# A change to a kernel

A Trainium2 kernel in Tile. Each change is traced through the code before it is run; then its result is given, and at the end why.

## The inputs

From the reference program:

~~~python
kernel_name = 'mk_seq_preln_d1_jaxref_r4_9ed6d1'
_drawn_inputs = setup_inputs
def setup_inputs(seed: int=0):
    np.random.seed(seed)
    _w = jnp.asarray
    def _L0_attn_setup():
        import jax, jax.numpy as jnp
        import numpy as np
        DIM = 256
        HEADS = 16
        DIM_HEAD = 64
        DIM_INNER = HEADS * DIM_HEAD
        def rms_norm(x, gamma):
            eps = 1e-12
            norm = jnp.maximum(jnp.linalg.norm(x, axis=-1, keepdims=True), eps)
            return x / norm * x.shape[-1] ** 0.5 * (gamma + 1.0)
        key = jax.random.key(seed)
        k1, k2, k3 = jax.random.split(key, 3)
        x = jax.random.normal(k1, (2, 512, DIM), dtype=jnp.float32)
        gamma = jnp.zeros((DIM,), dtype=jnp.float32)
        w_qkv = jax.random.normal(k2, (DIM, DIM_INNER * 3), dtype=jnp.float32) * DIM ** (-0.5)
        w_out = jax.random.normal(k3, (DIM_INNER, DIM), dtype=jnp.float32) * DIM_INNER ** (-0.5)
        return {'x': x, 'gamma': gamma, 'w_qkv': w_qkv, 'w_out': w_out}
    _L0_attn_in = _L0_attn_setup()
    def _L0_ffn_setup():
        import jax, jax.numpy as jnp
        import numpy as np
        NUM_EXPERTS = 8
        TOP_K = 2
        key = jax.random.key(seed)
        ks = jax.random.split(key, 4)
        B, S, H, F = (4, 1024, 256, 1024)
        x = jax.random.normal(ks[0], (B, S, H), dtype=jnp.float32)
        router_w = jax.random.normal(ks[1], (H, NUM_EXPERTS), dtype=jnp.float32) * 0.02
        w1 = jax.random.normal(ks[2], (H, F), dtype=jnp.float32) * 0.02
        b1 = jnp.zeros((F,), dtype=jnp.float32)
        w2 = jax.random.normal(ks[3], (F, H), dtype=jnp.float32) * 0.02
        b2 = jnp.zeros((H,), dtype=jnp.float32)
        return {'x': x, 'router_w': router_w, 'w1': w1, 'b1': b1, 'w2': w2, 'b2': b2}
    _L0_ffn_in = _L0_ffn_setup()
    _d = {'L0_attn_x': _L0_attn_in['x'], 'L0_attn_gamma': _L0_attn_in['gamma'], 'L0_attn_w_qkv': _L0_attn_in['w_qkv'], 'L0_attn_w_out': _L0_attn_in['w_out'], 'L0_ffn_router_w': _L0_ffn_in['router_w'], 'L0_ffn_w1': _L0_ffn_in['w1'], 'L0_ffn_b1': _L0_ffn_in['b1'], 'L0_ffn_w2': _L0_ffn_in['w2'], 'L0_ffn_b2': _L0_ffn_in['b2']}
    _x0 = _d['L0_attn_x']
    _d['L0_attn_x'] = jax.random.normal(jax.random.fold_in(jax.random.key(seed), 1), (8, 512, 256), dtype=_x0.dtype)
    del _x0
    return _d
def setup_inputs(seed=0):
    import zlib
    import numpy as np
    out = dict(_drawn_inputs(seed))
    spreads = {'L0_attn_gamma': (0.0, 0.416), 'L0_ffn_b1': (0.0, 0.1), 'L0_ffn_b2': (0.0, 0.1)}
    factors = {'L0_ffn_router_w': 8.0}
    for name, (base, spread) in spreads.items():
        noise = np.random.default_rng([zlib.crc32(name.encode()), seed]).standard_normal(out[name].shape)
        drawn = base * np.exp(spread * noise) if base else spread * noise
        out[name] = jnp.asarray(drawn.astype(out[name].dtype))
    for name, factor in factors.items():
        out[name] = (out[name] * factor).astype(out[name].dtype)
    return out
~~~

## The kernel

This version passes the check below.

~~~python
from contextlib import ExitStack
from math import log
import concourse.bass as bass
import concourse.tile as tile
from concourse import mybir
from concourse.bass import ts
from concourse.masks import make_identity
from concourse._compat import with_exitstack
F32 = mybir.dt.float32
F32R = mybir.dt.float32r
F16 = mybir.dt.float16
BF16 = mybir.dt.bfloat16
U32 = mybir.dt.uint32
AF = mybir.ActivationFunctionType
ALU = mybir.AluOpType
AX = mybir.AxisListType
PSUM = bass.MemoryType.PSUM
DRAM = bass.MemoryType.DRAM
HEADS = 16
DH = 64
LN_EPS = 1e-5
NORM_EPS = 1e-12
P = 128
LAG = 6
RING = 2
VW = 130
WARM = 54, 12, 8
EARLY = 6
HLB, HTB = 5, 7
SB = 4
XB = 4
class Ordered:
    def __init__(self, tc, engine, on=False):
        self.tc, self.engine, self.on, self.last = tc, engine, on, None
    def __getattr__(self, name):
        method = getattr(self.engine, name)
        def issue(*args, **kw):
            i = method(*args, **kw)
            if self.on:
                if self.last is not None:
                    self.tc.add_manual_dep(
                        i.ins, self.last.name,
                        mybir.DependencyInfo(
                            mybir.DependencyClass.NoSync, mybir.DependencyReason.DATA
                        ),
                        reason="order",
                    )
            self.last = i.ins
            return i
        return issue
class Core:
    def __init__(self, tc):
        nc = tc.nc
        self.tensor = Ordered(tc, nc.tensor, True)
        self.vector, self.scalar = Ordered(tc, nc.vector), Ordered(tc, nc.scalar)
        self.gpsimd, self.sync = Ordered(tc, nc.gpsimd), Ordered(tc, nc.sync)
    def keep_order(self, on):
        for e in (self.vector, self.scalar, self.gpsimd, self.sync):
            e.on = on
@with_exitstack
def preln_block(
    ctx: ExitStack,
    tc: tile.TileContext,
    x: bass.AP,
    gamma: bass.AP,
    w_qkv: bass.AP,
    w_out: bass.AP,
    router_w: bass.AP,
    w1: bass.AP,
    b1: bass.AP,
    w2: bass.AP,
    b2: bass.AP,
    out: bass.AP,
):
    nc = Core(tc)
    nc.keep_order(True)
    B, S, D = x.shape
    INNER = HEADS * DH
    NE = router_w.shape[1]
    NF = w1.shape[1] // P
    NT = S // P
    NC = D // P
    NP = HEADS // 2
    NTA = B * NT
    const = ctx.enter_context(tc.tile_pool(name="const", bufs=1))
    stat = ctx.enter_context(tc.tile_pool(name="stat", bufs=1))
    tiny = ctx.enter_context(tc.tile_pool(name="tiny", bufs=3))
    stage = ctx.enter_context(tc.tile_pool(name="stage", bufs=SB))
    dram = ctx.enter_context(tc.tile_pool(name="dram", bufs=1, space=DRAM))
    xr = x.rearrange("b (t p) d -> b p t d", p=P)
    outr = out.rearrange("b (t p) d -> b p t d", p=P)
    xs = {}
    def load_x(b, queues=(nc.sync,)):
        xs[b] = const.tile([P, NT, D], F32, tag="x", name=f"x{b}", bufs=XB)
        for i, q in enumerate(queues):
            rows = ts(i, NT // len(queues))
            q.dma_start(out=xs[b][:, rows, :], in_=xr[b][:, rows, :])
    def staged(name, src, eng, shape=(NC, 512)):
        t = stage.tile([P, *shape], F32, tag="stage", name=name)
        eng.dma_start(out=t, in_=src)
        return t
    wqkv_r = w_qkv.rearrange("(c p) f -> p c f", p=P)
    load_x(0, (nc.sync, nc.scalar))
    gam = const.tile([P, NC], F32, name="gam")
    nc.sync.dma_start(out=gam, in_=gamma.rearrange("(c p) -> p c", p=P))
    raw = {}
    for name, off, eng in (
        ("q0", 0, nc.scalar), ("k0", INNER, nc.sync), ("v0", 2 * INNER, nc.sync),
        ("v1", 2 * INNER + 512, nc.sync),
    ):
        t = staged(f"w_{name}", wqkv_r[:, :, off : off + 512], eng)
        raw[name] = [t[:, c, :] for c in range(NC)]
    w_r = const.tile([P, NC, NE], F32, name="w_r")
    b_1 = const.tile([P, NF], F32, name="b_1")
    b_2 = const.tile([P, D], F32, name="b_2")
    def load_small():
        nc.sync.dma_start(out=w_r, in_=router_w.rearrange("(c p) e -> p c e", p=P))
        nc.sync.dma_start(out=b_1, in_=b1.rearrange("(c p) -> p c", p=P))
        nc.sync.dma_start(out=b_2, in_=b2.partition_broadcast(P))
    ident = const.tile([P, P], F32, name="ident")
    make_identity(tc.nc, ident)
    halves = const.tile([P, 2, NT], F32, name="halves")
    nc.vector.memset(halves[:, 0, :], -0.5)
    nc.vector.memset(halves[:, 1, :], 0.5)
    ones = const.tile([P, P], F32, name="ones")
    nc.vector.memset(ones, 1.0)
    gam1 = const.tile([P, NC], F32, name="gam1")
    first = const.tile([P, 1], F32, name="first")
    nc.scalar.activation(first, ones[:, 0:1], AF.Exp)
    wqk = [const.tile([P, NC, 2, INNER], F16, name=f"wqk{i}") for i in range(2)]
    wr = const.tile([P, NC, 2 * NE], F16, name="wr")
    w1s = const.tile([P, 2, NC, NF * P], F16, name="w1s")
    w2s = const.tile([P, 2, NF, D], F16, name="w2s")
    def split(hi, lo, src, f, eng=nc.scalar):
        if eng is nc.scalar:
            eng.activation(hi, src, AF.Copy, scale=f)
        else:
            eng.tensor_scalar(hi, src, f, None, ALU.mult)
        return lambda: nc.vector.scalar_tensor_tensor(lo, src, f, hi, ALU.mult, ALU.subtract)
    sums = {}
    def square(name, col, src, scale=1.0):
        pool, what = (hl_p, "hT") if name in ("qk0", "v") else (stage, "stage")
        junk = pool.tile([P, 1024], BF16, tag=what, name="junk", bufs=HTB if what == "hT" else SB)
        nc.scalar.activation(
            junk[:, 0 : src.shape[-1]], src, AF.Square, scale=scale,
            accum_out=sums[name][:, col[0], col[1] : col[1] + 1],
        )
    def new_sums(name, k, m):
        sums[name] = stat.tile([P, k, m], F32, name=f"sums_{name}")
    def total(name):
        _, k, m = sums[name].shape
        pn = bank("pn")
        nc.tensor.matmul(
            pn[:, 0 : k * m], ones, sums[name].rearrange("p k m -> p (k m)"), start=True, stop=True
        )
        return pn[:, 0 : k * m].rearrange("p (k m) -> p k m", m=m), [
            pn[:, 128 * i : 128 * i + k] for i in range(1, 4)
        ]
    def added(pn):
        nc.vector.tensor_reduce(pn[1][0], pn[0], AX.X, ALU.add)
        return pn[1][0]
    def powers(name, pn):
        v, (n, u, s) = nc.vector, pn[1]
        u, s = u.bitcast(U32), s.bitcast(U32)
        v.tensor_scalar(n, n, 1e-30, 1e36, ALU.max, ALU.min)
        v.tensor_scalar(u, n.bitcast(U32), 23, None, ALU.logical_shift_right)
        v.tensor_scalar(u, u, 3, None, ALU.add)
        v.tensor_scalar(u, u, 1, None, ALU.logical_shift_right)
        v.tensor_scalar(s, u, -1, 202, ALU.mult, ALU.add)
        out = stat.tile([P, n.shape[1]], U32, name=f"s_{name}")
        v.tensor_scalar(out, s, 23, None, ALU.logical_shift_left)
        return out.bitcast(F32), u, s
    def inverses(name, u, s):
        v = nc.vector
        v.tensor_scalar(s, u, 52, None, ALU.add)
        si = stat.tile(list(u.shape), U32, name=f"si_{name}")
        v.tensor_scalar(si, s, 23, None, ALU.logical_shift_left)
        return si.bitcast(F32)
    factors = {}
    def with_gamma(name, s):
        f = stat.tile([P, 2, NC], F32, name=f"f_{name}")
        for i in range(2):
            nc.vector.tensor_scalar(f[:, i, :], gam1, s[:, i : i + 1], None, ALU.mult)
        return f
    def find_qk(half, n2):
        v = nc.vector
        added(n2)
        s, u, z = powers(f"qk{half}", n2)
        factors["qk", half] = with_gamma(f"qk{half}", s)
        def rest():
            ab = stat.tile([P, 2], U32, name=f"ab_{half}")
            w = stat.tile([P, 1], U32, name=f"w_{half}")
            v.tensor_copy(w, u[:, 1:2])
            v.tensor_tensor(z[:, 0:1], u[:, 0:1], w, ALU.add)
            v.tensor_scalar(z[:, 0:1], z[:, 0:1], 101, 254, ALU.add, ALU.min)
            v.tensor_scalar(w, z[:, 0:1], 1, None, ALU.logical_shift_right)
            v.tensor_tensor(u[:, 0:1], z[:, 0:1], w, ALU.subtract)
            v.tensor_scalar(ab[:, 0:1], u[:, 0:1], 23, None, ALU.logical_shift_left)
            v.tensor_scalar(ab[:, 1:2], w, 23, None, ALU.logical_shift_left)
            factors["out", half] = ab.bitcast(F32)
        return rest
    def find_v(n2):
        added(n2)
        s, u, z = powers("v", n2)
        factors["v"] = with_gamma("v", s)
        factors["1/v"] = inverses("v", u, z)
    def find_o(n2):
        added(n2)
        factors["o"], u, z = powers("o", n2)
        si = inverses("o", u, z)
        f = stat.tile([P, 2], F32, name="f_o")
        nc.vector.tensor_tensor(f, si[:, 0:2], factors["1/v"], ALU.mult)
        factors["1/ov"], factors["1/r"] = f, si[:, 2:3]
    def find_w(n2):
        v = nc.vector
        m = added(n2)
        b2 = stat.tile([P, 1], F32, name="b2_w")
        v.tensor_scalar(m, m, 1e34, None, ALU.min)
        v.tensor_scalar(b2, m[:, 1:2], 2.0, None, ALU.mult)
        v.scalar_tensor_tensor(m[:, 1:2], m[:, 0:1], 512.0, b2, ALU.mult, ALU.add)
        s, u, z = powers("w", n2)
        si = inverses("w", u, z)
        f = stat.tile([P, 1], F32, name="f_w")
        v.tensor_tensor(f, si[:, 1:2], si[:, 2:3], ALU.mult)
        factors["w1"], factors["1/w1"] = s[:, 0:1], si[:, 0:1]
        factors["h"], factors["w2"], factors["1/hw2"] = s[:, 1:2], s[:, 2:3], f
    x2d = [dram.tile([P, NT, D], F32, tag=f"x2_{b}", name=f"x2_{b}") for b in range(B - XB)]
    comb = stat.tile([P, B, NT], F32, name="comb")
    with ExitStack() as att:
        work = att.enter_context(tc.tile_pool(name="work", bufs=1))
        e_p = att.enter_context(tc.tile_pool(name="e", bufs=4))
        hl_p = att.enter_context(tc.tile_pool(name="hl", bufs=HLB))
        o_p = att.enter_context(tc.tile_pool(name="o", bufs=2))
        ps_s = att.enter_context(tc.tile_pool(name="ps_s", bufs=2, space=PSUM))
        ps_o = att.enter_context(tc.tile_pool(name="ps_o", bufs=1, space=PSUM))
        ps_m = att.enter_context(tc.tile_pool(name="ps_m", bufs=3, space=PSUM))
        QK = [
            [work.tile([P, 2, S], F16, tag=f"{n}{r}", name=f"{n}{r}") for n in ("QT", "KT")]
            for r in range(RING)
        ]
        VT = [work.tile([P, HEADS, VW], F16, tag=f"VT{r}", name=f"VT{r}") for r in range(NT)]
        for name, off in (("q1", 512), ("k1", INNER + 512)):
            raw[name] = []
            for c in range(NC):
                t = work.tile([P, 512], F32, tag="OT", name=f"w_{name}", bufs=8)
                nc.sync.dma_start(out=t, in_=wqkv_r[:, c, off : off + 512])
                raw[name].append(t)
        for b in range(1, XB):
            load_x(b)
        wv = [work.tile([P, NC, INNER], F16, name=f"wv{i}") for i in range(2)]
        wo = [work.tile([P, NP, D], F16, name=f"wo{i}") for i in range(2)]
        xnT, O, OT, po, hT = {}, {}, {}, {}, {}
        made = {}
        def done(*what):
            made[what] = made.get(what, 0) + 1
        def need(n, *what):
            assert made.get(what, 0) == n, (what, made.get(what))
        def bank(name):
            return ps_m.tile([P, S], F32, tag="pm", name=name)
        def part_qk(n, half, c, cols=slice(0, 512), eng=nc.scalar):
            i = "qk".index(n)
            hi, lo = (w[:, c, i, ts(half, 512)][:, cols] for w in wqk)
            src = raw[f"{n}{half}"][c][:, cols]
            for p in range(cols.start // P, cols.stop // P):
                done("wqk", NP // 2 * half + p)
            return split(hi, lo, src, factors["qk", half][:, i, c : c + 1], eng)
        def squares(name, i, key):
            for c in range(NC):
                square(name, (i, c), raw[key][c], gam1[:, c : c + 1])
        def find(fn, *args):
            pn = total(args[-1])
            return None, lambda: fn(*args[:-1], pn)
        def find_rest(fn, *args):
            pn = total(args[-1])
            return None, lambda: fn(*args[:-1], pn)()
        def split_qk1(n, c):
            part_qk(n, 1, c)()
        def split_wv(c, j):
            cols = ts(j, 512)
            f = factors["v"][:, j, c : c + 1]
            split(wv[0][:, c, cols], wv[1][:, c, cols], raw[f"v{j}"][c], f)()
            done("wv", j)
        raw_o = {}
        def load_wo(j):
            wo_r = w_out.rearrange("(c p) d -> p c d", p=P)
            raw_o[j] = staged(f"w_o{j}", wo_r[:, ts(j, 4), :], nc.sync, (4, D))
        def square_wo(j):
            square("o", (j, 0), raw_o[j].rearrange("p c d -> p (c d)"))
        def square_wr():
            square("o", (2, 0), w_r.rearrange("p c e -> p (c e)"))
        def split_wo(k):
            j, c = divmod(k, 2)
            pairs = slice(2 * k, 2 * k + 2)
            split(
                wo[0][:, pairs, :], wo[1][:, pairs, :], raw_o[j][:, 2 * c : 2 * c + 2, :],
                factors["o"][:, j : j + 1],
            )()
            done("wo", j)
        def split_wr():
            split(wr[:, :, 0:NE], wr[:, :, NE : 2 * NE], w_r, factors["o"][:, 2:3])()
            done("wr")
        norm1, norm2 = {}, {}
        def sums1(b, t):
            if b not in norm1:
                norm1[b] = [tiny.tile([P, NT, 2], F32, tag="mv", name="mv")]
            stats = tiny.tile([P, 6], F32, tag="stats", name="stats")
            nc.vector.bn_stats(stats, xs[b][:, t, :])
            nc.vector.bn_aggr(norm1[b][0][:, t, :], stats)
        def scale1(b):
            g = nc.vector if b == 0 else nc.gpsimd
            mv = norm1[b][0]
            both_p = tiny.tile([P, 2, NT], F32, tag="norm", name="norm")
            g.tensor_scalar(both_p[:, 0, :], mv[:, :, 1], LN_EPS, None, ALU.add)
            g.tensor_scalar(both_p[:, 1, :], mv[:, :, 1], float(D), 1e-30, ALU.mult, ALU.max)
            nc.gpsimd.tensor_tensor(both_p, both_p, halves, ALU.pow)
            nm = tiny.tile([P, NT], F32, tag="nm1", name="nm1")
            g.tensor_scalar(nm, mv[:, :, 0], -1.0, None, ALU.mult)
            rstd, norm = both_p[:, 0, :], both_p[:, 1, :]
            g.tensor_tensor(norm, norm, rstd, ALU.mult)
            g.tensor_scalar(norm, norm, NORM_EPS, float(D) ** -0.5, ALU.max, ALU.mult)
            norm1[b] = [nm, None, norm, rstd]
        def scale1_rest(b):
            norm, rstd = norm1[b][2:]
            nc.vector.reciprocal(norm, norm)
        def scale1_last(b):
            norm, rstd = norm1[b][2:]
            (nc.vector if b == 0 else nc.gpsimd).tensor_tensor(norm, norm, rstd, ALU.mult)
        xn = {}
        def normalize(norm, b, t, tag):
            if t == 0:
                pool, what = (stage, "stage") if (tag, b) != ("x", 0) else (e_p, "e")
                xn[tag, b] = pool.tile([P, NT, D], F32, tag=what, name=f"{tag}{b}")
            nm, _, sc = norm[b][:3]
            done("xn", tag, b)
            c = slice(t, t + 1)
            eng = nc.vector if (tag, b) == ("x", 0) and t >= NT // 2 else nc.gpsimd
            src = (xs if tag == "x" else x2)[b]
            eng.tensor_scalar(
                xn[tag, b][:, t, :], src[:, t, :], nm[:, c], sc[:, c], ALU.add, ALU.mult
            )
        def transpose_rows(b, c):
            if c == 0:
                xnT[b] = work.tile([P, NC, 2, S], F16, tag="xnT", bufs=2, name=f"xnT{b}")
            pt = bank("pt") if b else first_s[:, c, :]
            need(NT, "xn", "x", b)
            for t in range(NT):
                nc.tensor.transpose(pt[:, ts(t, P)], xn["x", b][:, t, ts(c, P)], ident)
            hi, lo = xnT[b][:, c, 0, :], xnT[b][:, c, 1, :]
            return (
                lambda: nc.scalar.copy(hi, pt),
                lambda: (nc.vector.tensor_tensor(lo, pt, hi, ALU.subtract), done("xnT", b)),
            )
        yhl, yT = {}, {}
        def split_y(b, k):
            y = xn["y", b].rearrange("p t d -> p (t d)")
            if k == 0:
                need(NT, "xn", "y", b)
                yhl[b] = stage.tile([P, 2, NT * D], F16, tag="stage", name=f"yhl{b}")
                nc.scalar.copy(yhl[b][:, 0], y)
                return
            hl = yhl.pop(b)
            for i in range(2):
                c = ts(i, NT * D // 2)
                nc.gpsimd.tensor_tensor(hl[:, 1, c], y[:, c], hl[:, 0, c], ALU.subtract)
            yT[b] = work.tile([P, 2, NT, NC, P], F16, tag="xnT", bufs=2, name=f"yT{b}")
            nc.sync.dma_start(
                out=yT[b].rearrange("p i t c q -> p (i t c) q"),
                in_=hl.rearrange("p i s -> p (i s)"),
                transpose=True,
            )
            done("yT", b)
        PARTS = ((0, 0), (1, 0), (0, 1))
        def make_v(b, t, j):
            pm = bank("pv")
            need(NC, "xnT", b)
            need(NC, "wv", j)
            assert b == 0 or made.get(("pv", b - 1), 0) >= 16 * (j + 1)
            k = 0
            for i, m in PARTS:
                for c in range(NC):
                    nc.tensor.matmul(
                        pm, xnT[b][:, c, i, ts(t, P)], wv[m][:, c, ts(j, 512)],
                        start=(k == 0), stop=(k == 3 * NC - 1),
                    )
                    k += 1
            vt = VT[t][:, 8 * j : 8 * j + 8, :]
            src = pm.rearrange("p (h e) -> p h e", e=DH)
            return (
                lambda: nc.scalar.copy(vt[:, :, 0:DH], src),
                lambda: (
                    nc.vector.tensor_tensor(
                        vt[:, :, DH + 2 : VW], src, vt[:, :, 0:DH], ALU.subtract
                    ),
                    done("v", b, j),
                ),
            )
        def project_qk(pair, n):
            b, p = divmod(pair, NP)
            need(NC, "xnT", b)
            need(2 * NC, "wqk", p)
            pm = bank("pqk")
            for k in range(3 * NC):
                c, (i, m) = k % NC, PARTS[k // NC]
                nc.tensor.matmul(
                    pm, wqk[m][:, c, n, ts(p, P)], xnT[b][:, c, i, :],
                    start=(k == 0), stop=(k == 3 * NC - 1),
                )
            dst = QK[pair % RING][n]
            hi, lo = dst[:, 0, :], dst[:, 1, :]
            def high():
                f = factors["out", p // (NP // 2)][:, n : n + 1]
                nc.scalar.activation(hi, pm, AF.Copy, scale=f)
            def low():
                f = factors["out", p // (NP // 2)][:, n : n + 1]
                nc.vector.scalar_tensor_tensor(lo, pm, f, hi, ALU.mult, ALU.subtract)
                done("qk", pair)
            return high, low
        def scores(n):
            pair, t = divmod(n, NT)
            need(2, "qk", pair)
            q, k = QK[pair % RING]
            ps = ps_s.tile([P, 2, S], F32, tag="ps", name="ps")
            for j, (i, m) in enumerate(PARTS):
                for h in range(2):
                    r = ts(h, DH)
                    nc.tensor.matmul(
                        ps[:, h, :], q[r, i, ts(t, P)], k[r, m, :], start=(j == 0), stop=(j == 2)
                    )
            mx = tiny.tile([P, 2], F32, tag="mx", name="mx", bufs=4)
            e = e_p.tile([P, 2, S], F32, tag="e", name="e")
            hl = hl_p.tile([P, 2, 2, S], F16, tag="hl", name="hl")
            hT[n] = hl_p.tile([P, 2, 2, NT, P], F16, tag="hT", name="hT", bufs=HTB)
            def top():
                nc.vector.tensor_reduce(mx, ps, AX.X, ALU.max, negate=True)
            def exp():
                for h in range(2):
                    nc.scalar.activation(e[:, h, :], ps[:, h, :], AF.Exp, bias=mx[:, h : h + 1])
            def high():
                nc.scalar.copy(hl[:, 0], e)
            def low():
                for h in range(2):
                    nc.gpsimd.tensor_tensor(hl[:, 1, h], e[:, h, :], hl[:, 0, h], ALU.subtract)
                nc.sync.dma_start(
                    out=hT[n].rearrange("p i h c q -> p (i h c) q"),
                    in_=hl.rearrange("p i h s -> p (i h s)"),
                    transpose=True,
                )
            return top, exp, high, low
        def weigh(n):
            pair, t = divmod(n, NT)
            b, p = divmod(pair, NP)
            need(NT, "v", b, p // 4)
            done("pv", b)
            if t % 2 == 0:
                po[n // 2] = ps_o.tile([P, 2, 2, DH + 1], F32, tag="po", name="po")
            dst, a = po[n // 2][:, t % 2], hT.pop(n)
            for h in range(2):
                for c in range(NT):
                    v = VT[c][:, 2 * p + h, :]
                    for i, w, m in ((0, v[:, 0 : DH + 1], DH + 1), (0, v[:, DH + 2 : VW], DH),
                                    (1, v[:, 0 : DH + 1], DH + 1)):
                        nc.tensor.matmul(
                            dst[:, h, 0:m], a[:, i, h, c, :], w,
                            start=(t % 2 == 0 and h == 0 and c == 0 and i == 0 and m == DH + 1),
                            stop=(t % 2 == 1 and h == 1 and c == NT - 1 and i == 1),
                            skip_group_check=True,
                        )
        def divide(k):
            pair, t = k // 2, k % 2 * 2
            rden = tiny.tile([P, 2, 2, 1], F32, tag="rden", name="rden")
            nc.vector.reciprocal(rden, po[k][:, :, :, DH : DH + 1])
            if t == 0:
                O[pair] = o_p.tile([P, NT, 2, DH], F32, tag="O", name=f"O{pair}")
            nc.vector.tensor_tensor(
                O[pair][:, t : t + 2], po.pop(k)[:, :, :, 0:DH],
                rden.to_broadcast([P, 2, 2, DH]), ALU.mult,
            )
            done("O", pair)
        def transpose_o(pair):
            need(2, "O", pair)
            pt = bank("pot")
            o = O.pop(pair).rearrange("p t h d -> p t (h d)")
            for t in range(NT):
                nc.tensor.transpose(pt[:, ts(t, P)], o[:, t, :], ident)
            OT[pair] = work.tile([P, 2, S], F16, tag="OT", name=f"OT{pair}", bufs=8)
            hi, lo = OT[pair][:, 0, :], OT[pair][:, 1, :]
            return (
                lambda: nc.scalar.copy(hi, pt),
                lambda: (
                    nc.vector.tensor_tensor(lo, pt, hi, ALU.subtract),
                    done("o", pair // 4),
                ),
            )
        def project(b, half, t):
            pm = bank("pp")
            need(NP // 2, "o", 2 * b + half)
            need(2, "wo", half)
            k = 0
            for i, m in PARTS:
                for p in range(half * NP // 2, (half + 1) * NP // 2):
                    o = OT[b * NP + p]
                    nc.tensor.matmul(
                        pm[:, :D], o[:, i, ts(t, P)], wo[m][:, p, :],
                        start=(k == 0), stop=(k == 3 * NP // 2 - 1),
                    )
                    k += 1
            xt, f = xs[b][:, t, :], factors["1/ov"][:, half : half + 1]
            if half == 0:
                return None, lambda: nc.vector.scalar_tensor_tensor(
                    xt, pm[:, :D], f, xt, ALU.mult, ALU.add
                )
            def add():
                nc.vector.scalar_tensor_tensor(xt, pm[:, :D], f, xt, ALU.mult, ALU.add)
                if t < NT - 1:
                    return
                if b < B - XB:
                    nc.gpsimd.dma_start(out=x2d[b], in_=xs[b])
                else:
                    x2[b] = xs[b]
            return None, add
        def sums2(b, t):
            if b not in norm2:
                norm2[b] = [tiny.tile([P, NT, 2], F32, tag="mv2", name="mv2")]
            stats = tiny.tile([P, 6], F32, tag="stats", name="stats")
            nc.vector.bn_stats(stats, x2[b][:, t, :])
            nc.vector.bn_aggr(norm2[b][0][:, t, :], stats)
        def scale2(b):
            g, mv = nc.gpsimd, norm2[b][0]
            t = tiny.tile([P, 2, NT], F32, tag="pow2", name="pow2")
            g.tensor_scalar(t[:, 0, :], mv[:, :, 1], LN_EPS, None, ALU.add)
            g.tensor_scalar(t[:, 1, :], mv[:, :, 0], -1.0, None, ALU.mult)
            g.tensor_tensor(t[:, 0, :], t[:, 0, :], halves[:, 0, :], ALU.pow)
            norm2[b] = [t[:, 1, :], None, t[:, 0, :]]
        def router_logits(b):
            pl = bank("pl")
            need(1, "yT", b)
            need(1, "wr")
            for t in range(NT):
                dst = pl[:, ts(t, 2 * NE)]
                for c in range(NC):
                    nc.tensor.matmul(
                        dst, yT[b][:, 0, t, c, :], wr[:, c, :],
                        start=(t == 0 and c == 0), stop=False, skip_group_check=True,
                    )
                    nc.tensor.matmul(
                        dst[:, 0:NE], yT[b][:, 1, t, c, :], wr[:, c, 0:NE],
                        start=False, stop=(t == NT - 1 and c == NC - 1), skip_group_check=True,
                    )
            lg = tiny.tile([P, NT, 2 * NE], F32, tag="lg", name="lg")
            lgs[b] = lg
            src, f = pl[:, 0 : NT * 2 * NE], factors["1/r"]
            return lambda: nc.scalar.activation(lg, src, AF.Copy, scale=f), None
        lgs = {}
        def route(b):
            prob = tiny.tile([P, NT, NE], F32, tag="prob", name="prob")
            one = tiny.tile([P, NT, 1], F32, tag="one", name="one")
            best = tiny.tile([P, NT, 8], F32, tag="best", name="best")
            tops, v = best[:, :, 0:2], nc.vector
            ones8 = one.to_broadcast([P, NT, NE])
            def best_of(t):
                v.max(best[:, t, :], prob[:, t, :])
            g = nc.gpsimd
            return [
                lambda: g.tensor_tensor(
                    prob, lgs[b][:, :, 0:NE], lgs[b][:, :, NE : 2 * NE], ALU.add
                ),
                lambda: v.tensor_reduce(one, prob, AX.X, ALU.max),
                lambda: g.tensor_tensor(prob, prob, ones8, ALU.subtract),
                lambda: nc.scalar.activation(prob, prob, AF.Exp),
                lambda: v.tensor_reduce(one, prob, AX.X, ALU.add),
                lambda: v.reciprocal(one, one),
                lambda: g.tensor_tensor(prob, prob, ones8, ALU.mult),
                lambda: [best_of(t) for t in range(NT)],
                lambda: v.tensor_reduce(one, tops, AX.X, ALU.add),
                lambda: v.reciprocal(one, one),
                lambda: g.tensor_tensor(tops, tops, one.to_broadcast([P, NT, 2]), ALU.mult),
                lambda: v.tensor_reduce(comb[:, b, :], tops, AX.X, ALU.add),
            ]
        routes = {}
        def route_step(b, k):
            if k == 0:
                routes[b] = route(b)
            routes[b][k]()
        def both(fn, *args):
            for part in fn(*args) or ():
                if part is not None:
                    part()
        cold = hl_p.tile([P, 256], F16, tag="hT", name="cold", bufs=HTB)
        nc.gpsimd.memset(cold, 0.0)
        warm = ps_s.tile([P, 2, S], F32, tag="ps", name="warm")
        first_s = ps_s.tile([P, 2, S], F32, tag="ps", name="first_s")
        def warm_up(n):
            for i in range(n):
                nc.tensor.matmul(warm[:, 0, 0:256], cold[:, 0:P], cold, start=True, stop=True)
        warm_up(WARM[0])
        for r in range(NT):
            nc.gpsimd.memset(VT[r][:, :, DH : DH + 2], 1.0)
        for t in range(NT):
            sums1(0, t)
        nc.vector.tensor_scalar_add(gam1, gam, 1.0)
        scale1(0)
        for name, k, m in (("qk0", 2, NC), ("v", 2, NC), ("qk1", 2, NC), ("o", 3, 1), ("w", 3, 2)):
            new_sums(name, k, m)
        for i in range(2):
            squares("qk0", i, "qk"[i] + "0")
        scale1_rest(0)
        scale1_last(0)
        for t in range(NT):
            normalize(norm1, 0, t, "x")
        rest = find_qk(0, total("qk0"))
        parts = [transpose_rows(0, c) for c in range(NC)]
        warm_up(WARM[1])
        for high, _ in parts:
            high()
        cols = slice(0, P)
        for _, low in parts:
            low()
        wq, wk = [[part_qk(n, 0, c, cols) for c in range(NC)] for n in "qk"]
        cols = slice(P, 2 * P)
        next_lows = [part_qk(n, 0, c, cols) for n in "qk" for c in range(NC)]
        for low in wq:
            low()
        rest()
        for low in wk:
            low()
        squares("v", 0, "v0")
        pairs = [project_qk(0, n) for n in range(2)]
        warm_up(WARM[2])
        for high, low in pairs:
            high()
            low()
        squares("v", 1, "v1")
        for low in next_lows:
            low()
        cols = slice(2 * P, 4 * P)
        last_lows = [part_qk(n, 0, c, cols) for n in "qk" for c in range(NC)]
        lows = []
        def start_v():
            find_v(total("v"))
        def take_last():
            for low in last_lows:
                low()
        NS = B * NP * NT
        units = {}
        def at(step, pos, fn, *args):
            step += pos == "d"
            units.setdefault((step, pos), []).append((fn, args))
        def square_w(n, j):
            i = (0, 2)[n - 1]
            t = raw_w[n, j].rearrange("p c d -> p (c d)")
            square("w", (i, j), t)
        def square_b1():
            square("w", (1, 0), b_1)
            nc.vector.memset(sums["w"][:, 1, 1:2], 0.0)
        raw_w = {}
        def load_w(n, j):
            if n == 1:
                src = w1.rearrange("(c p) f -> p c f", p=P)[:, :, ts(j, 512)]
                raw_w[n, j] = staged(f"w_1{j}", src, nc.sync)
            else:
                src = w2.rearrange("(c p) d -> p c d", p=P)[:, ts(j, 4), :]
                raw_w[n, j] = staged(f"w_2{j}", src, nc.sync, (4, D))
        def split_w(n, j, i):
            t = raw_w[n, j]
            if n == 1:
                cols = ts(j, 512)
                split(w1s[:, 0, i, cols], w1s[:, 1, i, cols], t[:, i, :], factors["w1"])()
            else:
                r, q = slice(4 * j + 2 * i, 4 * j + 2 * i + 2), slice(2 * i, 2 * i + 2)
                split(w2s[:, 0, r, :], w2s[:, 1, r, :], t[:, q, :], factors["w2"])()
        for c in range(NC):
            at(0, "e", split_wv, c, 0)
            at(1, "e", split_wv, c, 1)
            at(4, "e", split_qk1, "q", c)
            at(5, "e", split_qk1, "k", c)
        at(-1, "d", start_v)
        at(0, "d", take_last)
        for i in range(2):
            at(i, "d", squares, "qk1", i, "qk"[i] + "1")
        at(3, "b", find_rest, find_qk, 1, "qk1")
        at(2, "d", load_small)
        for j in range(2):
            at(3 + j, "d", load_wo, j)
            at(5 + j, "d", square_wo, j)
        at(5, "d", square_wr)
        at(10, "b", find, find_o, "o")
        at(11, "d", split_wr)
        for k in range(4):
            at((11, 12, 14, 16)[k], "e", split_wo, k)
        for n in (1, 2):
            for j in range(2):
                at(16 + 4 * n + 2 * j, "d", load_w, n, j)
                at(20 + 4 * n + 2 * j, "d", square_w, n, j)
                at(26 + 16 * n + 8 * j, "d", load_w, n, j)
                for i in range(2):
                    at(30 + 16 * n + 8 * j + 4 * i, "e", split_w, n, j, i)
        at(31, "d", square_b1)
        at(44, "b", find, find_w, "w")
        for b in range(B):
            s0 = 16 * b
            for p in range(NP):
                at(s0 + 2 * p - 2, "a", project_qk, b * NP + p, 0)
                at(s0 + 2 * p - 2, "a", project_qk, b * NP + p, 1)
                if (b, p) != (B - 1, NP - 1):
                    at(s0 + 2 * p + 1 + LAG // 2 + 1, "b", transpose_o, b * NP + p)
            for t in range(NT):
                at(s0 + 13 + 2 * t, "a", project, b, 0, t)
                at(s0 + 3 + 2 * t if b else (5, 5, 7, 9)[t], "a", make_v, b, t, 1)
                at(s0 - 5 + 2 * t if b else (1, 1, 1, 2)[t], "a", make_v, b, t, 0)
            if b + 1 < B:
                at(s0 - 5 if b else 5, "d", scale1_rest, b + 1)
                at(s0 - 4 if b else 5, "d", scale1_last, b + 1)
                for t in range(NT):
                    at(s0 + 21 + 2 * t, "a", project, b, 1, t)
                    at(s0 - 9 + t // 2 if b else 2 + t // 2, "d", sums1, b + 1, t)
                    at(s0 + (1 + t if b else 6 + t // 2), "d", normalize, norm1, b + 1, t, "x")
                at(s0 - 6 if b else 4, "d", scale1, b + 1)
                if b + XB < B:
                    at(s0 + 33, "d", load_x, b + XB)
                for c in range(NC):
                    at(s0 + (6 if b else 8) + 2 * c, "b", transpose_rows, b + 1, c)
        del units[-2, "a"]
        def run(step, pos):
            later = []
            for fn, args in units.pop((step, pos), []):
                parts = fn(*args)
                if parts and pos in "ab":
                    later.append(parts)
            return later
        def finish(later):
            for parts in later:
                for part in parts:
                    if part is not None:
                        part()
        order = [*range(B - XB, B), *range(B - XB)]
        x2, hs, res, wide = {}, {}, {}, {}
        def load_x2(b):
            x2[b] = hl_p.tile([P, NT, D], F32, tag="hT", name=f"x2s_{b}", bufs=HTB)
            nc.sync.dma_start(out=x2[b], in_=x2d[b])
        def make_y(b):
            return [
                *[(sums2, b, t) for t in range(NT)], (scale2, b),
                *[(normalize, norm2, b, t, "y") for t in range(NT)],
                (split_y, b, 0), (split_y, b, 1),
            ]
        def expand(j, f):
            b = order[j]
            if j % 2:
                if f % 2 == 0:
                    wide[b, f // 2] = work.tile(
                        [P, 2, 2, S], F16, tag=f"VT{f // 2}", name=f"h{b}_{f}"
                    )
                t = wide[b, f // 2][:, f % 2]
            elif f < NT:
                t = work.tile([P, 2, S], F16, tag=f"{('QT', 'KT')[f % 2]}{f // 2}", name=f"h{b}_{f}")
            else:
                t = work.tile([P, 2, S], F16, tag="OT", name=f"h{b}_{f}", bufs=8)
            hs[b, f] = t[:, 0, :], t[:, 1, :]
            ph = ps_s.tile([P, 2, S], F32, tag="ps", name="ph")[:, 0, :]
            k = 0
            for i, m in PARTS:
                for c in range(NC):
                    nc.tensor.matmul(
                        ph, w1s[:, m, c, ts(f, P)], yT[b][:, i, :, c, :],
                        start=(k == 0), stop=(k == 3 * NC - 1),
                    )
                    k += 1
            h = e_p.tile([P, S], F32, tag="e", name="h")
            hi, lo = hs[b, f]
            def gelu():
                nc.scalar.activation(
                    h, ph, AF.Gelu_apprx_tanh, bias=b_1[:, f : f + 1], scale=factors["1/w1"]
                )
                nc.scalar.activation(hi, h, AF.Copy, scale=factors["h"])
            return gelu, lambda: nc.vector.scalar_tensor_tensor(
                lo, h, factors["h"], hi, ALU.mult, ALU.subtract
            )
        def contract(j, t):
            b = order[j]
            if t == 0:
                res[b] = hl_p.tile([P, NT, D], F32, tag="hl", name=f"res{b}")
            pf = bank("pf")
            k = 0
            for f in range(NF):
                for i, m in PARTS:
                    nc.tensor.matmul(
                        pf[:, :D], hs[b, f][i][:, ts(t, P)], w2s[:, m, f, :],
                        start=(k == 0), stop=(k == 3 * NF - 1),
                    )
                    k += 1
            r = res[b][:, t, :]
            nc.vector.scalar_tensor_tensor(
                r, pf[:, :D], factors["1/hw2"], b_2, ALU.mult, ALU.add
            )
            nc.vector.scalar_tensor_tensor(
                r, r, comb[:, b, t : t + 1], x2[b][:, t, :], ALU.mult, ALU.add
            )
            nc.sync.dma_start(out=outr[b][:, t, :], in_=r)
        ND = NS // 2
        r0, r1 = order[:2]
        for k, item in enumerate(make_y(r0)):
            at(ND - 18 + (0, 0, 1, 1, 2, 3, 4, 5, 6, 7, 8)[k], "d", *item)
        at(ND - 7, "b", router_logits, r0)
        for k in range(12):
            at(ND - 6 + (0, 1, 2, 3, 4, 4, 5, 6, 6, 6, 7, 8)[k], "d", route_step, r0, k)
        for k, item in enumerate(make_y(r1)):
            at(ND - 12 + k if k < 9 else ND - 9 + k, "d", *item)
        for f in range(EARLY):
            at(ND + f // 2, "a", expand, 0, f)
        def take_lows():
            for low in lows:
                low()
            lows.clear()
        def take_highs(groups):
            for high, low in groups:
                if high is not None:
                    high()
                if low is not None:
                    lows.append(low)
        for d in range(ND + LAG // 2 + 1):
            steps = [scores(n) for n in (2 * d, 2 * d + 1)] if d < ND else []
            for top, _, _, _ in steps:
                top()
            take_lows()
            run(d, "d")
            groups = run(d, "a")
            for _, exp, _, _ in steps:
                exp()
            run(d, "e")
            take_highs(groups)
            take_lows()
            for _, _, high, low in steps:
                high()
                low()
            w = 2 * d - LAG
            if 0 <= w < NS:
                weigh(w)
                weigh(w + 1)
                divide(w // 2)
            take_highs(run(d, "b"))
            run(d, "z")
        take_lows()
        assert not units, units
        beside = {}
        def put(j, i, *item):
            beside.setdefault((j, i), []).append(item)
        for t in range(NT):
            put(1, t, both, project, B - 1, 1, t)
        for j in range(1, B):
            b = order[j]
            if j + 1 < B:
                for k, item in enumerate(make_y(order[j + 1])):
                    if j == 1:
                        put(j, (0, 0, 1, 1, 2, 3, 3, 4, 4, 5, 6)[k], *item)
                    else:
                        put(j - (k < 9), (5, 5, 6, 6, 7, 8, 8, 9, 9, 1, 2)[k], *item)
            if j + 3 < B and order[j + 3] < B - XB:
                put(j, 11, load_x2, order[j + 3])
            put(j, 0, both, router_logits, b)
            for k in range(12):
                put(j, min(k + 1, 11), route_step, b, k)
        nc.scalar.activation(first, ones[:, 0:1], AF.Gelu_apprx_tanh)
        later = expand(0, EARLY)
        both(transpose_o, B * NP - 1)
        finish([later])
        def step(at, fn, *args):
            fn(*args)
            for item in beside.pop(at, []):
                item[0](*item[1:])
        for j in range(B + 1):
            for k in range(NT):
                for f in (2 * k, 2 * k + 1) if j < B else ():
                    if j or f > EARLY:
                        step((j, 3 * k + f % 2), both, expand, j, f)
                if j > 0:
                    step((j, 3 * k + 2), contract, j - 1, k)
        assert not beside, beside
_INS = [
    "L0_attn_x", "L0_attn_gamma", "L0_attn_w_qkv", "L0_attn_w_out", "L0_ffn_router_w",
    "L0_ffn_w1", "L0_ffn_b1", "L0_ffn_w2", "L0_ffn_b2",
]
_OUTS = [((8, 512, 256), "float32")]
def kernel(**inputs):
    import numpy as _np
    import concourse.bacc as _bacc
    import concourse.tile as _tile
    from concourse import mybir as _mybir
    from concourse.bass_utils import run_bass_kernel_spmd as _run
    nc = _bacc.Bacc("TRN2", target_bir_lowering=False, num_devices=1)
    arrays, args = {}, []
    for name in _INS:
        a = _np.ascontiguousarray(inputs[name])
        arrays[f"in_{name}_dram"] = a
        args.append(
            nc.dram_tensor(
                f"in_{name}_dram", a.shape, _mybir.dt.from_np(a.dtype), kind="ExternalInput"
            ).ap()
        )
    for i, (shape, dtype) in enumerate(_OUTS):
        dt = _mybir.dt.from_np(_np.dtype(dtype))
        args.append(nc.dram_tensor(f"out_{i}_dram", shape, dt, kind="ExternalOutput").ap())
    with _tile.TileContext(nc, schedule_with_timeline_sim=True) as tc:
        preln_block(tc, *args)
    r = _run(nc, [arrays], core_ids=[0])
    got = tuple(r.results[0][f"out_{i}_dram"] for i in range(len(_OUTS)))
    return got[0]
~~~

## The check

Each version is built for the chip and then run in the instruction-level simulator with its race detector on. The run must end, and the outputs must be finite and agree with the reference within bounds. A version can fail by a data race, a semaphore race, a deadlock, NaN or inf, wrong values, a read of memory that it has not written, or a refusal by the build. The simulator fills memory that was never written with NaN and refuses most reads of bytes that still belong to an earlier tile. Tile gives a tile its slot at its first write; tiles of one tag take their slots in the order in which the code first writes them, while other ready work may be reordered; a deadlock over slots is found when the kernel is built.

## Change 1, to the kernel above

~~~diff
--- before.py
+++ after.py
@@ -139,7 +139,7 @@
         return lambda: nc.vector.scalar_tensor_tensor(lo, src, f, hi, ALU.mult, ALU.subtract)
     sums = {}
     def square(name, col, src, scale=1.0):
-        pool, what = (hl_p, "hT") if name in ("qk0", "v") else (stage, "stage")
+        pool, what = (hl_p, "hT") if name in ("qk0", "v", "qk1") else (stage, "stage")
         junk = pool.tile([P, 1024], BF16, tag=what, name="junk", bufs=HTB if what == "hT" else SB)
         nc.scalar.activation(
             junk[:, 0 : src.shape[-1]], src, AF.Square, scale=scale,
@@ -180,7 +180,7 @@
     def with_gamma(name, s):
         f = stat.tile([P, 2, NC], F32, name=f"f_{name}")
         for i in range(2):
-            nc.vector.tensor_scalar(f[:, i, :], gam1, s[:, i : i + 1], None, ALU.mult)
+            nc.scalar.activation(f[:, i, :], gam1, AF.Copy, scale=s[:, i : i + 1])
         return f
     def find_qk(half, n2):
         v = nc.vector
@@ -264,8 +264,8 @@
             for p in range(cols.start // P, cols.stop // P):
                 done("wqk", NP // 2 * half + p)
             return split(hi, lo, src, factors["qk", half][:, i, c : c + 1], eng)
-        def squares(name, i, key):
-            for c in range(NC):
+        def squares(name, i, key, chunks=range(NC)):
+            for c in chunks:
                 square(name, (i, c), raw[key][c], gam1[:, c : c + 1])
         def find(fn, *args):
             pn = total(args[-1])
@@ -610,6 +610,7 @@
         rest = find_qk(0, total("qk0"))
         parts = [transpose_rows(0, c) for c in range(NC)]
         warm_up(WARM[1])
+        squares("v", 0, "v0", [0])
         for high, _ in parts:
             high()
         cols = slice(0, P)
@@ -623,13 +624,15 @@
         rest()
         for low in wk:
             low()
-        squares("v", 0, "v0")
+        squares("v", 0, "v0", [1])
+        squares("v", 1, "v1", [0])
         pairs = [project_qk(0, n) for n in range(2)]
         warm_up(WARM[2])
         for high, low in pairs:
             high()
             low()
-        squares("v", 1, "v1")
+        squares("v", 1, "v1", [1])
+        squares("qk1", 0, "q1", [0])
         for low in next_lows:
             low()
         cols = slice(2 * P, 4 * P)
@@ -670,13 +673,14 @@
                 split(w2s[:, 0, r, :], w2s[:, 1, r, :], t[:, q, :], factors["w2"])()
         for c in range(NC):
             at(0, "e", split_wv, c, 0)
-            at(1, "e", split_wv, c, 1)
+            at(2 + c, "e", split_wv, c, 1)
             at(4, "e", split_qk1, "q", c)
             at(5, "e", split_qk1, "k", c)
+        at(-1, "d", take_last)
         at(-1, "d", start_v)
-        at(0, "d", take_last)
-        for i in range(2):
-            at(i, "d", squares, "qk1", i, "qk"[i] + "1")
+        at(-1, "d", squares, "qk1", 0, "q1", [1])
+        at(0, "d", squares, "qk1", 1, "k1", [0])
+        at(1, "d", squares, "qk1", 1, "k1", [1])
         at(3, "b", find_rest, find_qk, 1, "qk1")
         at(2, "d", load_small)
         for j in range(2):
@@ -708,17 +712,17 @@
                 at(s0 + 3 + 2 * t if b else (5, 5, 7, 9)[t], "a", make_v, b, t, 1)
                 at(s0 - 5 + 2 * t if b else (1, 1, 1, 2)[t], "a", make_v, b, t, 0)
             if b + 1 < B:
-                at(s0 - 5 if b else 5, "d", scale1_rest, b + 1)
-                at(s0 - 4 if b else 5, "d", scale1_last, b + 1)
+                at(s0 - 5 if b else 4, "d", scale1_rest, b + 1)
+                at(s0 - 4 if b else 4, "d", scale1_last, b + 1)
                 for t in range(NT):
                     at(s0 + 21 + 2 * t, "a", project, b, 1, t)
-                    at(s0 - 9 + t // 2 if b else 2 + t // 2, "d", sums1, b + 1, t)
-                    at(s0 + (1 + t if b else 6 + t // 2), "d", normalize, norm1, b + 1, t, "x")
-                at(s0 - 6 if b else 4, "d", scale1, b + 1)
+                    at(s0 - 9 + t // 2 if b else 1 + t // 2, "d", sums1, b + 1, t)
+                    at(s0 + (1 + t if b else 5 + t // 2), "d", normalize, norm1, b + 1, t, "x")
+                at(s0 - 6 if b else 3, "d", scale1, b + 1)
                 if b + XB < B:
                     at(s0 + 33, "d", load_x, b + XB)
                 for c in range(NC):
-                    at(s0 + (6 if b else 8) + 2 * c, "b", transpose_rows, b + 1, c)
+                    at(s0 + (6 + 2 * c if b else 8 + c), "b", transpose_rows, b + 1, c)
         del units[-2, "a"]
         def run(step, pos):
             later = []
~~~

### Trace

**Step 1. The hunks, in order.**
- `square`: "qk1" junk moves from pool `stage`, tag "stage", to `hl_p`, tag "hT".
- `with_gamma`: two `nc.vector.tensor_scalar` become `nc.scalar.activation(..., AF.Copy, scale=s[:, i : i + 1])`. It touches `f_*`, `gam1` and `s`.
- `squares`: gains `chunks=range(NC)`.
- Prologue: the v squares are issued in four pieces at new places, and q1 chunk 0 is squared before the loop.
- Units: `split_wv(c, 1)` moves to 2 and 3 "e"; `take_last` to -1 "d", ahead of `start_v`; the remaining qk1 squares to -1, 0 and 1 "d".
- Batch 1 norm: `sums1`, `scale1`, `scale1_rest`, `scale1_last` and `normalize` move one step earlier; `transpose_rows(1, c)` moves from 8, 10 to 8, 9 "b".

**Step 2. Junk in "hT": does the slot ring still turn?** HTB is 7. The largest tile of the tag is 4096 bytes per partition (`[P, 2, 2, NT, P]` F16), and the junk is 2048, so the slot size does not grow. `cold` holds one slot until `warm_up(WARM[2])`. The prologue's junk tiles are 4 for qk0, 4 for v and 1 for qk1. Each is touched by one ACT instruction only, so six slots rotate behind it.

In the loop, `at` adds one to a "d" step, so the qk1 junks come at d = 0, 1 and 2, each before that step's `low()`. First writes run: junk, hT0, hT1; junk, hT2, hT3; junk, hT4, hT5; hT6, hT7. At d = 2 the junk meets four live hT tiles, so five slots are taken. At d = 3, hT6 is the seventh live tile and hT7 waits for `weigh(0)` (w = 2·3 − 6 = 0). That is a PE matmul, and its inputs hT0 and VT do not depend on hT7. The wait is on the sync DMA, which no instruction before `weigh(0)` on PE needs. No cycle arises.

**Step 3. Is the new ACT form of `with_gamma` legal, and is `s` in place?** `s` is `stat.tile([P, n.shape[1]], U32)` bitcast to F32, in SBUF and written by `v.tensor_scalar(out, s, 23, ...)` before `with_gamma` is called. The scale is a `[P, 1]` fp32 slice. The Trainium skill's ScalarE page states that scale may be a per-partition pointer operand and that the result is func(scale·in + bias), which gives the same gam1·s product. `split_wo` already passes the same kind of slice through `factors["o"][:, j : j + 1]`. Output `f[:, i, :]` and input `gam1` are both `[P, 2]`.

Ordering: `f_qk0` now comes from ACT, and its readers are ACT `split` and DVE `scalar_tensor_tensor`. Tile derives the semaphores from these accesses.

**Step 4. Can the ordered ACT queue now block on itself?** For qk0 the chain is ACT squares, PE `total`, DVE `powers`, ACT `with_gamma`. The PE work ahead of `total` is `warm_up(WARM[0])`, which reads only `cold`. No link needs a later ACT instruction.

For v at d = 0: PE issues `scores(0)`, `scores(1)`, then `total("v")`; DVE issues `top`, `take_last`, `added`, `powers`; ACT then runs `with_gamma`, the q1 chunk 1 square and the exps. The scores need QK from the prologue's `high`/`low`, issued earlier. `take_last` reads highs that ACT issued in `part_qk` before the loop. The exps come after with no one upstream waiting on them.

For qk1, `find_rest` issues `total` at 3 "b" and its lambda runs in step 4's first `take_lows`. `split_qk1` follows at 4 "e" and 5 "e", so `factors["qk", 1]` exists by then.

**Step 5. Are all sum columns written once before their reads?** `sums["v"]` gets (0,0) after `warm_up(WARM[1])`, (0,1) and (1,0) before `project_qk(0, n)`, and (1,1) after the pair's lows. `total("v")` is at d = 0. `sums["qk1"]` gets (0,0) before the loop, (0,1) at d = 0, (1,0) at d = 1 and (1,1) at d = 2; `total("qk1")` is at 3 "b". Eight squares, eight columns, no NaN left. The sources `raw["v0"]`, `raw["v1"]`, `raw["q1"]` and `raw["k1"]` are filled by early DMAs, and `gam1` is set before `scale1(0)`.

**Step 6. `take_last` and low weights.** It now precedes project_qk(1, ·) at 0 "a", which reads column block 1; that block is covered by `next_lows`. Blocks 2 and 3 are read from step 2. Moving the writes earlier closes this at once.

**Step 7. Does delaying `split_wv(c, 1)` break a need?** `done("wv", 1)` reaches 2 at 3 "e". The first `make_v(0, t, 1)` is at 5 "a", so `need(NC, "wv", j)` holds. Half 0 is done at 0 "e" and first used at 1 "a". The factor it reads was made at d = 0.

**Step 8. Does "stage" (4 slots) jam, with v1 kept until step 3 and `xn` opened at 6?** The opening holders are q0, k0, v0 and v1. q0 and k0 are released by `take_last` at d = 0, v0 after 0 "e", v1 after 3 "e". The next first writes are wo0 (d = 4), wo1 (d = 5), then at d = 6 junk o0, junk wr, xn1, and at d = 7 junk o1. wo0 and wo1 hold two slots until 12 and 16. Two remain: the junks free after one ACT instruction, xn1 takes one slot until the transposes at 9 "b", and junk o1 takes the other. wo0 does not need v1's slot. The ring moves.

**Step 9. Batch 1 normalization in order?** In units: `sums1` at d = 2, 2, 3, 3; `scale1` at 4; `scale1_rest` then `scale1_last` at 5, in the order registered; `normalize` at 6, 6, 7, 7; `transpose_rows(1, 0)` at 8 "b" with `need(NT, "xn", "x", 1)` met. `x1` was loaded before the loop. The tiny tags have three buffers; batch 2's `sums1` opens at d = 8, so they suffice.

**Step 10. PSUM "pm" (3 banks) at step 9.** `make_v(0, 3, 1)` uses one bank and its low is taken before "b". Then `transpose_o(2)` and `transpose_rows(1, 1)` take two; their lows go first in step 10, ahead of `project_qk(6, ·)`'s two. Step 10 "b" then has only `find_o`. `done("xnT", 1)` reaches 2 in step 10, before `make_v(1, 0, 0)` at 11. The xnT tag has two slots for xnT[0] and xnT[1].

**Step 11. Weighing.** No fault was found. The riskiest new access is the qk1 junk sharing the hT ring with transposes in flight. It closes because each junk is finished by its single `nc.scalar.activation(junk...)` and hT7's wait ends with `weigh(w)`, which does not depend on it. The second riskiest is the ACT `with_gamma`, closed by the write of `out` in `powers`. The forecast is that the version passes.

Verdict before the run: it passes the check (chance of passing: 93 in 100).

### Result

The version passed the check.

## Why change 1 passed

A near version deadlocked:

~~~text
DeadlockException: Deadlock detected!
Tile junk_352 (needed by I-353, InstActivation from kernel.py::38) is waiting for a slot of tag 'stage' of pool 'stage' (bufs=4); all of that tag's slots are held by w_k0_76, w_q0_74, w_v0_78, w_v1_80.
Tile ps_442 (needed by I-443, InstMatmult from kernel.py::38) is waiting for a slot of tag 'ps' (without tag= or offset=, a tile's tag is its name) of pool 'ps_s' (bufs=2); all of that tag's slots are held by ps_362, ps_373.
If the tiles on a line above must be live at the same time, raise bufs= for their tag or give some of them another tag.
  line 906, in kernel: with _tile.TileContext(nc, schedule_with_timeline_sim=True) as tc:
~~~

From that version to this one:

~~~diff
--- before.py
+++ after.py
@@ -140,5 +140,5 @@
     sums = {}
     def square(name, col, src, scale=1.0):
-        pool, what = (hl_p, "hT") if name in ("qk0", "v") else (stage, "stage")
+        pool, what = (hl_p, "hT") if name in ("qk0", "v", "qk1") else (stage, "stage")
         junk = pool.tile([P, 1024], BF16, tag=what, name="junk", bufs=HTB if what == "hT" else SB)
         nc.scalar.activation(
~~~

`squares("qk1", 0, "q1", [0])` now stands before the loop, when all four "stage" slots still hold w_q0, w_k0, w_v0 and w_v1. The changed test `name in ("qk0", "v", "qk1")` sends its junk to "hT", HTB = 7, where earlier junks end after one ACT instruction and `cold` ends with `warm_up(WARM[2])`; the transposes' tiles are first written later.

The near version lacks only that name. Its junk_352 asks for "stage", and the message lists those four weights as holders. ACT is kept in order by `keep_order(True)`. The square precedes the `part_qk` calls that build `last_lows`, whose ACT copies read w_q0 and w_k0; `take_last` reads them after that. The holders therefore need ACT instructions queued behind the one that waits. The ps line is most likely a consequence: ps_362 and ps_373 would be the first two score tiles, whose exps are also behind I-353 on ACT.

In the kernel before the change the q1 squares came after `take_last` in the same step and the k1 squares one step later, so "stage" had slots free. The rule comes from the message and from the code's `add_manual_dep` ordering: a tile must not wait for a slot whose release is queued behind its own writer.

On a chip. No chip run of this version is shown, and a pass in the simulator leaves that open.

The trace in hindsight. The deciding step is 2: it counts the prologue junks (4 for qk0, 4 for v, 1 for qk1), notes that each is touched by one ACT instruction, and follows the ring to hT7 waiting for `weigh(0)`. Those counts hold on recount.

No step that the verdict rests on is false; step 1's "at new places" is loose, since the squares of v0 chunk 1 and v1 chunk 1 stay where they stood. Step 8 lists the four opening "stage" holders and their release, but does not say that the moved q1 square would have met them all had its tag stayed "stage"; the near run shows that. The pass settles, for the simulator, the doubts on the ACT form of `with_gamma`, the delayed `split_wv` and the earlier batch 1 norm.

To carry over. When a scratch tile's writer is moved earlier on an engine kept in program order, list who holds every slot of its tag at the new place, and check that a slot is free, or that some holder can be released without any work that is queued behind that writer or depends on such work.
